# A change to a kernel

A Trainium2 kernel in Tile. Each change is traced through the code before it is run; then its result is given, and at the end why.

## The inputs

From the reference program:

~~~python
kernel_name = 'mk_gnn_ffn_d1_gnn_r8_071fa7'
~~~

The reference program's inputs, by name, type and shape:

~~~text
x: float32 [6250, 256]
src: int32 [100000]
dst: int32 [100000]
edge_attr_96: float32 [100000, 96]
L0_gnn_u: float32 [8, 64]
L0_gnn_W1: float32 [608, 1024]
L0_gnn_b1: float32 [1024]
L0_gnn_W2: float32 [1024, 256]
L0_gnn_b2: float32 [256]
L0_ffn_gate_w: float32 [256, 16]
L0_ffn_gate_b: float32 [16]
L0_ffn_w1: float32 [16, 256, 512]
L0_ffn_b1: float32 [16, 512]
L0_ffn_w2: float32 [16, 512, 256]
L0_ffn_b2: float32 [16, 256]
L0_ffn_gamma: float32 [256]
L0_ffn_beta: float32 [256]
~~~

## The kernel

This version passes the check below. Parts that the changes do not touch are left out, as marked.

~~~python
from contextlib import ExitStack
import concourse.bass as bass
import concourse.tile as tile
from concourse import mybir
from concourse.bass import IndirectOffsetOnAxis, ds
from concourse.masks import make_identity
from concourse._compat import with_exitstack
F32 = mybir.dt.float32
BF16 = mybir.dt.bfloat16
I32 = mybir.dt.int32
U32 = mybir.dt.uint32
AF = mybir.ActivationFunctionType
OP = mybir.AluOpType
AX = mybir.AxisListType
PSUM = bass.MemoryType.PSUM
DRAM = bass.MemoryType.DRAM
# ... lines 17 to 24 stand in the diff
FS = 5
SB = 256
NA = 14
# ... lines 28 to 34 stand in the diff
def kernel_body(
    ctx: ExitStack,
    tc: tile.TileContext,
    x: bass.AP,
    dst: bass.AP,
    edge: bass.AP,
    u: bass.AP,
    w1: bass.AP,
    b1: bass.AP,
# ... lines 44 to 52 left out
):
    nc = tc.nc
    N, D = x.shape
    E, EF = edge.shape
    GF = u.shape[1]
    HID = w1.shape[1]
    NE = gate_w.shape[1]
    NT = N // P
    EJ = E // P
    EP = P * RR
    DC = D // 128
    HC = HID // 128
    FF = 512
    FC = FF // 128
    W2O = DC * FF
    B1O = W2O + FC * D
    WROW = B1O + FC
# ... lines 70 to 83 stand in the diff
    y_d = dram.tile([2 * N, D], F32, name="y_d")
    def halves(o, i):
        return [(o[a:z], i[a:z]) for a, z in ((0, PA), (PA, P))]
    const = ctx.enter_context(tc.tile_pool(name="const", bufs=1))
    row_i = const.tile([128, 128], F32, name="row_i")
    nc.gpsimd.iota(row_i, pattern=[[1, 128]], base=0, channel_multiplier=0,
                   allow_small_or_imprecise_dtypes=True)
    part_i = const.tile([128, 1], F32, name="part_i")
    nc.gpsimd.iota(part_i, pattern=[[0, 1]], base=0, channel_multiplier=1,
                   allow_small_or_imprecise_dtypes=True)
    ident = const.tile([128, 128], F32, name="ident")
# ... lines 95 to 105 left out
    before = const.tile([128, 128], F32, name="before")
    eps_t = const.tile([P, 1], F32, name="eps_t")
    nc.vector.memset(eps_t, EPS)
    meta = ctx.enter_context(tc.tile_pool(name="meta", bufs=1))
    ne_n = meta.tile([P, NT], F32, name="ne_n")
    rc_n = meta.tile([P, NT], F32, name="rc_n")
# ... lines 112 to 115 left out
    cnt_f = meta.tile([P, NT], F32, name="cnt_f")
# ... lines 117 to 119 left out
    wgt = ctx.enter_context(tc.tile_pool(name="wgt", bufs=1))
    w1x = wgt.tile([128, DC, HID], F32, name="w1x")
    w1a = wgt.tile([EF, 3, HID], F32, name="w1a")
    w2s = wgt.tile([128, HC, D], F32, name="w2s")
    b1c = wgt.tile([128, HC], F32, name="b1c")
    c1 = wgt.tile([128, HC], F32, name="c1")
    u0 = wgt.tile([GF, 1], F32, name="u0")
    gws = wgt.tile([128, DC, NE], F32, name="gws")
    gbs = wgt.tile([P, NE], F32, name="gbs")
    b2b = wgt.tile([P, D], F32, name="b2b")
    fill = wgt.tile([128, DR], F32, name="fill")
# ... lines 131 to 135 left out
    rawp = edges.enter_context(tc.tile_pool(name="raw", bufs=2, side="right"))
# ... lines 137 to 142 left out
    def load_edges(i):
        c, s, n = chunks[i]
        e0, J = REG[c]
        raw = rawp.tile([P, RR, JS, EF], F32, name="raw")
        src = edge[e0:e0 + EP * J].rearrange("(p r j) f -> p r j f", p=P, j=J)
        for o, i_ in halves(raw[:, :, :n], src[:, :, s:s + n]):
            nc.sync.dma_start(o.rearrange("p r j f -> p r (j f)"), i_.rearrange("p r j f -> p r (j f)"))
        raws[i] = raw
    rwp = edges.enter_context(tc.tile_pool(name="rw", bufs=2, side="right"))
    ix = edges.enter_context(tc.tile_pool(name="ix", bufs=1, side="right"))
    chp = edges.enter_context(tc.tile_pool(name="ch", bufs=1, side="right"))
    banks = ctx.enter_context(ExitStack())
    eps = banks.enter_context(tc.tile_pool(name="eps", bufs=1, space=PSUM))
    mlp = ExitStack()
    ld = mlp.enter_context(tc.tile_pool(name="ld", bufs=2))
    ga = mlp.enter_context(tc.tile_pool(name="ga", bufs=4))
    wk = mlp.enter_context(tc.tile_pool(name="wk", bufs=2))
    htp = mlp.enter_context(tc.tile_pool(name="ht", bufs=HC + 1))
    gtp = mlp.enter_context(tc.tile_pool(name="gt", bufs=2))
    sm = mlp.enter_context(tc.tile_pool(name="sm", bufs=2))
    xrp = mlp.enter_context(tc.tile_pool(name="xr", bufs=1))
    pTp = banks.enter_context(tc.tile_pool(name="pT", bufs=2, space=PSUM))
    pHp = banks.enter_context(tc.tile_pool(name="pH", bufs=2, space=PSUM))
    pOp = banks.enter_context(tc.tile_pool(name="pO", bufs=2, space=PSUM))
    pGp = banks.enter_context(tc.tile_pool(name="pG", bufs=1, space=PSUM))
# ... lines 168 to 194 stand in the diff
        k3, b3 = (t[c].rearrange("p r j -> p (r j)") for t in (keep, bar))
        nc.vector.tensor_tensor(k3, di[:, 0:L], di[:, 1:L + 1], op=OP.is_equal)
        nc.vector.tensor_scalar(b3, k3, 2.0, -1.0, op0=OP.mult, op1=OP.add)
# ... lines 198 to 217 stand in the diff
        nc.vector.tensor_scalar(misfit, bad[0:1, :], 1.0, None, op0=OP.min)
        nc.vector.tensor_scalar(nf, bad, 0.0, None, op0=OP.is_equal)
    prevs = {}
    stored = [False] * len(JR)
# ... lines 222 to 228 stand in the diff
            rw = rwp.tile([P, RR, JS, 2 * EF], F32, name="rw")
            bcast = [P, RR, EF]
            for j in reversed(range(n)):
                x_j, su, mx = raw[:, :, j, :], rw[:, :, j, 0:EF], rw[:, :, j, EF:]
                if prev is None:
                    nc.scalar.copy(su, x_j)
                    nc.scalar.copy(mx, x_j)
                    prev = x_j, x_j
                else:
                    nc.vector.tensor_tensor(su, prev[0], keep[c][:, :, s + j, None].to_broadcast(bcast), op=OP.mult)
                    nc.vector.tensor_tensor(mx, prev[1], bar[c][:, :, s + j, None].to_broadcast(bcast), op=OP.min)
                    yield 1.9, False, None
                    nc.vector.tensor_tensor(su, su, x_j, op=OP.add)
                    nc.vector.tensor_tensor(mx, mx, x_j, op=OP.max)
                    prev = su, mx
                    if j:
                        yield 1.9, True, None
            prevs[c] = prev
            r0 = PAD + EP * sum(JR[:c])
            to = rows_d[r0:r0 + EP * J].rearrange("(p r j) f -> p r j f", p=P, j=J)
# ... lines 249 to 261 stand in the diff
    def for_pe(fn):
        deferred.append((clock[0], fn))
    def tell_pe(now=False):
        while deferred and (now or deferred[0][0] < clock[0]):
            deferred.pop(0)[1]()
            told[0] = -1 if now else clock[0]
    def edge_stream():
        parts, of = [], 0
        def next_part():
            for cost in parts.pop(0)():
                yield cost
            stored[of] = not parts
        def ready():
            return not deferred and (clock[0] < 0 or told[0] < clock[0])
        for cost, whole, end in steps():
            yield cost
            if whole and parts and ready():
                yield from next_part()
            if end is not None:
                while parts:
                    tell_pe(True)
# ... lines 283 to 292 stand in the diff
            yield from next_part()
    chain = [None]
    def chain_runs(c):
        prev = prevs.pop(c)
        ct = chp.tile([P, RR, 2 * EF], F32, name="ct")
        kb, kp, kb2 = (chp.tile([P, RR], F32, name=nm) for nm in ("kbar", "kp", "kbar2"))
        def over_runs():
            nc.vector.tensor_scalar(kb, kall[:, c], 2.0, -1.0, op0=OP.mult, op1=OP.add)
            nc.vector.tensor_scalar(kb, kb, BIG, None, op0=OP.mult)
# ... lines 302 to 307 left out
            for r in reversed(range(RR - 1)):
                to = ct[:, r, 0:EF], ct[:, r, EF:]
# ... lines 310 to 316 left out
            over_runs.pk = pk = eps.tile([EF, 3, P], F32, name="ps")
# ... lines 318 to 339 left out
            over_runs.pc = pc = eps.tile([P, 2 * EF], F32, name="ps")
            for h in range(2):
                nc.tensor.transpose(pc[:, h * EF:(h + 1) * EF], chain[0][:, h, 1:], ident[:EF, :EF])
        def to_runs():
            tmp = chp.tile([P, RR, EF], F32, name="tmp")
            for h, k, o0, o1 in ((0, kp, OP.mult, OP.add), (1, kb2, OP.min, OP.max)):
                cs = ct[:, :, h * EF:(h + 1) * EF]
                nc.vector.tensor_tensor(tmp, over_runs.pc[:, None, h * EF:(h + 1) * EF].to_broadcast([P, RR, EF]),
                                        k[:, :, None].to_broadcast([P, RR, EF]), op=o0)
                nc.vector.tensor_tensor(cs, cs, tmp, op=o1)
                yield 1.9
            nc.gpsimd.dma_start(carry_d[EP * c:EP * (c + 1)].rearrange("(p r) f -> p r f", p=P), ct)
        return [over_runs, over_partitions, to_runs]
# ... lines 353 to 359 stand in the diff
        nc.vector.tensor_tensor(dsx, ident[:100, None, :100].to_broadcast([100, QB, 100]),
                                dsf[:, :, None].to_broadcast([100, QB, 100]), op=OP.mult)
        ps_b = eps.tile([P, NBK], F32, name="ps")
        nc.tensor.matmul(ps_b, ones[:100, :P], dsx.rearrange("p q k -> p (q k)"), start=True, stop=True)
        nc.scalar.copy(b1r, ps_b)
    nhalf = ix.tile([P, NT], F32, name="nhalf")
    acc1 = ix.tile([P, NT], F32, name="acc1")
    acc2 = ix.tile([P, NT], F32, name="acc2")
    blk_f = ix.tile([P, NT], F32, name="blk_f")
    blk_i = ix.tile([P, NT], I32, name="blk_i")
    rp = ix.tile([P, NT + 1], F32, name="rp")
# ... lines 371 to 378 left out
        nc.vector.tensor_scalar(before, row_i, part_i, None, op0=OP.is_gt)
# ... lines 380 to 382 left out
    def node_cols(b):
        g0 = sum(IB[:b])
        return GRP[g0 + IB[b] - 1][0], GRP[g0][1]
    def find_block(t):
        junk = ix.tile([P, NBK], BF16, name="junk")
        nc.scalar.activation(junk, b1r, AF.Sign, scale=-1.0, bias=nhalf[:, t:t + 1], accum_out=acc1[:, t:t + 1])
    def take_blocks(a, z):
        cols = slice(a, z)
        nc.vector.tensor_scalar(blk_f[:, cols], acc1[:, cols], float(NBK), 0.5, op0=OP.add, op1=OP.mult)
        nc.vector.tensor_scalar(blk_f[:, cols], blk_f[:, cols], -1.0, 0.0, op0=OP.add, op1=OP.max)
        nc.vector.tensor_copy(blk_i[:, cols], blk_f[:, cols])
        for t in reversed(range(a, z)):
            gbs_[t] = ix.tile([P, KB], I32, name="gb", bufs=4)
            nc.gpsimd.indirect_dma_start(out=gbs_[t], out_offset=None, in_=dst_b,
                                         in_offset=IndirectOffsetOnAxis(ap=blk_i[:, t:t + 1], axis=0))
    gbs_ = {}
    def find_edge(t):
        junk = ix.tile([P, NBK], BF16, name="junk")
        nc.scalar.activation(junk[:, :KB], gbs_.pop(t), AF.Sign, scale=-1.0, bias=nhalf[:, t:t + 1],
                             accum_out=acc2[:, t:t + 1])
    ends = {}
    def bounds(b):
        a, z = node_cols(b)
        n = z - a
        cols = slice(a, z)
        nc.vector.tensor_scalar(rp[:, cols], acc2[:, cols], float(KB), 0.5, op0=OP.add, op1=OP.mult)
        nc.vector.scalar_tensor_tensor(rp[:, cols], blk_f[:, cols], float(KB), rp[:, cols], op0=OP.mult, op1=OP.add)
        ends[b] = ps_e = pGp.tile([P, GS * NE], F32, name="pg")
        nc.tensor.matmul(ps_e[:, :n], sh, rp[:, cols], start=True, stop=False)
        nc.tensor.matmul(ps_e[:, :n], wrap, rp[:, a + 1:z + 1], start=False, stop=True)
    def counts(b):
        a, z = node_cols(b)
        cols = slice(a, z)
        cnt = ix.tile([P, NT], F32, name="cnt")[:, 0:z - a]
        nc.vector.tensor_sub(cnt, ends[b], rp[:, cols])
        nc.vector.scalar_tensor_tensor(cnt, cnt, nf, cnt_f[:, cols], op0=OP.mult, op1=OP.add)
# ... lines 419 to 424 stand in the diff
        cols = slice(a, z)
        c = region[sum(IB[:b + 1]) - 1]
        def tmp(name, dt=F32):
            return ix.tile([P, NT], dt, name=name)[:, 0:n]
        end = tmp("end")
        nc.vector.tensor_copy(end, ends[b][:, :n])
        ends[b] = end
        f, e0, J, q0, m = tmp("f"), tmp("e0"), tmp("J"), tmp("q0"), tmp("m")
        nc.vector.tensor_scalar(f, rp[:, cols], float(E - 1), None, op0=OP.min)
        nc.vector.memset(e0, float(REG[0][0]))
        nc.vector.memset(J, float(JR[0]))
        nc.vector.memset(q0, 0.0)
        for k in range(1, c + 1):
            nc.vector.tensor_scalar(m, f, float(REG[k - 1][0]), None, op0=OP.is_lt)
            for t, d in ((e0, REG[k][0] - REG[k - 1][0]), (J, JR[k] - JR[k - 1]), (q0, EP)):
                nc.vector.scalar_tensor_tensor(t, m, float(d), t, op0=OP.mult, op1=OP.add)
        q, q_i, rj = tmp("q"), tmp("q_i", I32), tmp("rj")
        nc.vector.reciprocal(rj, J)
        nc.vector.tensor_sub(q, f, e0)
        nc.vector.scalar_tensor_tensor(q, q, 0.5, rj, op0=OP.add, op1=OP.mult)
        nc.vector.tensor_scalar(q, q, -0.5, None, op0=OP.add)
        nc.vector.tensor_copy(q_i, q)
        nc.vector.tensor_copy(q, q_i)
        nc.vector.tensor_scalar(q, q, 1.0, None, op0=OP.add)
        nc.vector.tensor_mul(m, q, J)
        nc.vector.tensor_add(m, m, e0)
        nc.vector.scalar_tensor_tensor(cross[:, cols], end, nf, m, op0=OP.mult, op1=OP.is_gt)
        nc.vector.tensor_scalar(gate_m[:, cols], cross[:, cols], 2.0, -1.0, op0=OP.mult, op1=OP.add)
        nc.vector.tensor_scalar(gate_m[:, cols], gate_m[:, cols], BIG, None, op0=OP.mult)
        nc.vector.tensor_scalar(m, q, float(EP), -2.0 * EP, op0=OP.is_equal, op1=OP.mult)
        nc.vector.tensor_add(q, q, m)
        nc.vector.tensor_add(q, q, q0)
        nc.vector.tensor_scalar(next_i[:, cols], q, nf, 0.0, op0=OP.mult, op1=OP.max)
        nc.vector.scalar_tensor_tensor(m, e0, -2.0, f, op0=OP.mult, op1=OP.add)
        nc.vector.scalar_tensor_tensor(m, J, float(-EP), m, op0=OP.mult, op1=OP.add)
        nc.vector.tensor_scalar(m, m, float(PAD + E), None, op0=OP.add)
        nc.vector.tensor_sub(m, m, node_i[:, cols])
        nc.vector.scalar_tensor_tensor(first_i[:, cols], m, nf, node_i[:, cols], op0=OP.mult, op1=OP.add)
    G = [{} for _ in GRP]
    def take_x(g):
        a, z = GRP[g]
        xt = ld.tile([P, GS, D], F32, name="xt", bufs=3)
        nc.sync.dma_start(xt[:, :z - a], x[a * P:z * P].rearrange("(i p) d -> p i d", p=P))
        G[g]["xt"] = xt
    def stats_x(g, half):
        a, z = GRP[g]
        n, xt = z - a, G[g]["xt"]
        if half == 0:
            G[g]["mv"] = sm.tile([P, GS, 2], F32, name="mva")
        for i in range(n)[half * 2:half * 2 + 2]:
            bs = sm.tile([P, 6], F32, name="bsa")
            nc.vector.bn_stats(bs, xt[:, i, :])
            nc.vector.bn_aggr(G[g]["mv"][:, i, :], bs)
    def root_x(g):
        n = GRP[g][1] - GRP[g][0]
        G[g]["rs"] = rs = sm.tile([P, GS], F32, name="rsa")
        nc.scalar.activation(rs[:, :n], G[g]["mv"][:, :n, 1], AF.Sqrt, bias=eps_t)
# ... lines 482 to 494 left out
    def keep_x(g):
        n = GRP[g][1] - GRP[g][0]
        xt = G[g]["xt"]
        for i in range(n):
            nc.scalar.activation(xt[:, i, :], xt[:, i, :], AF.Identity, scale=G[g]["rs1"][:, i:i + 1],
                                 bias=G[g]["nb"][:, i:i + 1])
        nc.gpsimd.tensor_tensor(xt[:, :n], xt[:, :n], b2b[:, None, :].to_broadcast([P, n, D]), op=OP.add)
    def take_edges(c, g, i):
        t = GRP[g][0] + i
        if i == 0:
            G[g]["at"] = ld.tile([P, GS, 2 * EF], F32, name="at")
            G[g]["a3"] = wk.tile([P, GS, EF], F32, name="a3")
        nc.gpsimd.indirect_dma_start(out=G[g]["at"][:, i, :], out_offset=None,
                                     in_=rows_d[0:PAD + EP * sum(JR[:c + 1]), :],
                                     in_offset=IndirectOffsetOnAxis(ap=first_i[:, t:t + 1], axis=0))
    def take_carry(c, g, i):
        t = GRP[g][0] + i
        cg = ga.tile([P, 2 * EF], F32, name="cg")
        nc.gpsimd.indirect_dma_start(out=cg, out_offset=None, in_=carry_d[0:EP * (c + 1), :],
                                     in_offset=IndirectOffsetOnAxis(ap=next_i[:, t:t + 1], axis=0))
        G[g].setdefault("cg", []).append(cg)
    def join_edges(g, i):
        t, gi, cg = GRP[g][0] + i, G[g]["at"][:, i, :], G[g]["cg"][i]
        nc.vector.scalar_tensor_tensor(gi[:, 0:EF], cg[:, 0:EF], cross[:, t:t + 1], gi[:, 0:EF],
                                       op0=OP.mult, op1=OP.add)
        nc.vector.scalar_tensor_tensor(gi[:, EF:], cg[:, EF:], gate_m[:, t:t + 1], gi[:, EF:],
                                       op0=OP.min, op1=OP.max)
    def mask_edges(g, i):
        t, gi = GRP[g][0] + i, G[g]["at"][:, i, :]
        nc.scalar.activation(gi, gi, AF.Copy, scale=ne_n[:, t:t + 1])
        nc.scalar.activation(G[g]["a3"][:, i, :], gi[:, 0:EF], AF.Copy, scale=rc_n[:, t:t + 1])
    def turn(g, k):
        n = GRP[g][1] - GRP[g][0]
        if "inT" not in G[g]:
            G[g]["inT"] = wk.tile([128, DC + 3, GS * P], F32, name="inT")
        rows_k = 128 if k < DC else EF
        pT = pTp.tile([128, GS * P], F32, name="pT")
        for i in range(n):
            if k < DC:
                src = G[g]["xn"][:, i, k * 128:(k + 1) * 128]
            else:
                src = G[g]["a3"][:, i, :] if k == DC + 2 else G[g]["at"][:, i, (k - DC) * EF:(k - DC + 1) * EF]
            nc.tensor.transpose(pT[:rows_k, i * P:(i + 1) * P], src, ident[:P, :P])
        nc.scalar.copy(G[g]["inT"][:rows_k, k, :n * P], pT[:rows_k, :n * P])
# ... lines 539 to 541 left out
        pH = pHp.tile([128, GS * P], F32, name="pH")
# ... lines 543 to 552 left out
    def output(g, i):
        pO = pOp.tile([P, D], F32, name="pO")
# ... lines 555 to 559 left out
        nc.vector.tensor_add(xt[:, i, :], G[g]["pO"][i], xt[:, i, :])
# ... lines 561 to 574 left out
    def norm_b(g):
        a, z = GRP[g]
        G[g]["xr"] = xr = xrp.tile([P, GS, 2, DR], F32, name="xr")
# ... lines 578 to 587 left out
            nc.tensor.transpose(pT[:, i * P:(i + 1) * P], G[g]["xr"][:, i, 0, k * 128:(k + 1) * 128], ident[:P, :P])
# ... lines 589 to 613 left out
        G[g]["mk"] = mk = gtp.tile([P, GS, 2, NE], F32, name="mk")
# ... lines 615 to 630 left out
        n, xr, mk, dv = z - a, G[g]["xr"], G[g]["mk"], G[g]["dv"]
# ... lines 632 to 653 left out
    MB = {"x1": 0}
    def open_experts():
# ... lines 656 to 659 left out
        for nm, bufs in (("tb", 1), ("wp", 3), ("xg", 4), ("bk", 3)):
            MB[nm] = pools.enter_context(tc.tile_pool(name=nm, bufs=bufs, side="right"))
# ... lines 662 to 696 left out
        nc.vector.tensor_scalar(full, full, float(NA), 0.0, op0=OP.add, op1=OP.max)
# ... lines 698 to 703 left out
        pe = eps.tile([1, 2, n], F32, name="ps")
# ... lines 705 to 731 left out
        nc.vector.scalar_tensor_tensor(skip, jc, float(SB), skip, op0=OP.mult, op1=OP.add)
        nc.vector.tensor_scalar(jc, jc, float(SB), q, op0=OP.mult, op1=OP.min)
# ... lines 734 to 738 left out
        ps = pGp.tile([128, n], F32, name="pg")
# ... lines 740 to 747 left out
        t0 = MB["x1"]
# ... lines 749 to 759 left out
    BL = [{} for _ in range(NB)]
# ... lines 761 to 770 left out
    def turn_block(b):
# ... lines 772 to 778 left out
        BL[b]["to"] = to_i = MB["xg"].tile([128, 2], I32, name="to_i")
# ... lines 780 to 786 left out
    def run_block(b, end):
        xT, wt, xb = (BL[b][nm] for nm in ("xT", "wt", "xb"))
        hb = MB["bk"].tile([128, FC, SB], F32, name="hb")
        pB = [pHp.tile([128, 2, SB], F32, name="pH") for _ in range(FC // 2)]
# ... lines 791 to 803 left out
        pY = pOp.tile([128, 2, D], F32, name="pO")
# ... lines 805 to 811 left out
        for h in range(2):
            nc.scalar.activation(yb[:, h, :], yb[:, h, :], AF.Copy, scale=xb[:, h, D:D + 1])
            d = nc.gpsimd.indirect_dma_start(out=y_d[:, :],
                                             out_offset=IndirectOffsetOnAxis(ap=BL[b]["to"][:, h:h + 1], axis=0),
# ... lines 816 to 818 left out
            nc.gpsimd.memset(gap, 0.0)
        if b + 3 < end:
            load_block(b + 3)
    tasks = []
    def at_slot(T, fn, *a, cost=0.0):
        tasks.append((T, len(tasks), fn, a, cost))
    stream = edge_stream()
    def edges_until(c):
        while not stored[c]:
            tell_pe(True)
            next(stream)
    def run_edges(us):
# ... lines 831 to 837 stand in the diff
            at_slot(B + m, hidden, g, m)
        for i in range(n):
            at_slot(B + HC + i, output, g, i)
    for g, (a, z) in enumerate(GRP):
        B, n = SLOTS * g, z - a
        if g:
            if g > 1:
                at_slot(B - 17, take_x, g)
                at_slot(B - 14, stats_x, g, 0, cost=1.2)
                at_slot(B - 13, stats_x, g, 1, cost=1.2)
            at_slot(B - 11, root_x, g)
# ... lines 849 to 860 stand in the diff
                at_slot(B - 3 + k - DC, turn, g, k)
        for i in range(n):
            at_slot(B + HC + 1 + i, residual, g, i, cost=1.1)
# ... lines 864 to 871 stand in the diff
        at_slot(B + SLOTS + 6, logits, g)
        at_slot(B + SLOTS + 7, choose, g, cost=2.2)
        at_slot(B + SLOTS + 8, rank, g, cost=1.3)
        at_slot(B + SLOTS + 9, rank_2, g)
        at_slot(B + SLOTS + 10, place, g, cost=1.5)
        for i in range(n):
            at_slot(B + SLOTS + 10 + i // 2, send, g, i)
    T = SLOTS * (NG - 3) + 21
# ... lines 880 to 883 left out
    for b in range(3):
        at_slot(T + 4 + b, load_block, b)
    T = SLOTS * (NG - 1) + HC + GRP[-1][1] - GRP[-1][0]
    at_slot(T, turn_block, 0)
    for b in range(NA):
        at_slot(T + 1.6 * b, run_block, b, NB)
    at_slot(T + 13, count_all)
    at_slot(T + 14, table_rest)
# ... lines 892 to 908 stand in the diff
        at_slot(T + 1, counts, b, cost=1.0)
    def fill_rows():
        nc.vector.memset(fill[:, D + 1:], float(2 * N))
        for h in range(SB // 128):
# ... lines 913 to 976 stand in the diff
        dst_v = dst.rearrange("(a b) -> a b", b=P)
        for lo in range(0, N, NC):
            acc = [wk.tile([128, DC + 3, GS * P], F32, name="inT").rearrange("p k n -> p (k n)")[:EF + 1] for _ in range(2)]
            nc.vector.memset(acc[0], 0.0)
            nc.vector.memset(acc[1], -BIG)
            with tc.For_i(0, EJ, 1) as i:
                nc.vector.memset(et[:, EF:], 1.0)
                nc.sync.dma_start(et[:, 0:EF], edge[ds(i * P, P), :])
# ... lines 985 to 996 left out
            for n0 in range(0, min(NC, N - lo), P):
                n = min(P, NC - n0, N - lo - n0)
                po = pOp.tile([P, D], F32, name="pO")
                for h in range(2):
                    nc.tensor.transpose(po[:n, h * (EF + 1):(h + 1) * (EF + 1)], acc[h][:, n0:n0 + n],
                                        ident[:EF + 1, :EF + 1])
                nc.scalar.copy(ob[:n].rearrange("p h f -> p (h f)"), po[:n, 0:2 * (EF + 1)])
                nc.sync.dma_start(rows_d[lo + n0:lo + n0 + n, :].rearrange("p (h f) -> p h f", h=2), ob[:n, :, 0:EF])
# ... lines 1005 to 1036 stand in the diff
        T, credit = 0, SLOT
        clock[0] = 0
        for slot, _, fn, args, cost in tasks:
            while slot > T:
                tell_pe()
                while credit > 0:
                    cost_e = next(stream, None)
# ... lines 1044 to 1050 stand in the diff
            fn(*args)
            credit -= cost
        for b in range(NA, NS):
            run_block(b, NS)
            if b % 3 == 0 and b // 3 - NA // 3 - 1 <= NT // FS:
                load_x1()
    with tc.If(nc.values_load(MB["more"][0:1, 0:1]) != 0):
# ... lines 1058 to 1066 left out
    with tc.tile_pool(name="yl", bufs=4) as yl, tc.tile_pool(name="ft", bufs=3) as ft, \
            tc.tile_pool(name="fm", bufs=FS + 2) as fm, tc.manual_schedule():
        ys, outs, sums = {}, {}, {}
        def load_y(t0):
            ys[t0] = [yl.tile([P, FS, D], F32, name="yk%d" % k) for k in range(2)]
# ... lines 1072 to 1085 left out
        def norm_y(t0):
# ... lines 1087 to 1090 left out
            outs[t0] = o = ft.tile([P, FS, D], F32, name="o")
# ... lines 1092 to 1099 left out
        for t0 in range(0, 3 * FS, FS):
            load_y(t0)
        for t0 in range(0, NT, FS):
# ... lines 1103 to 1109 left out
def kernel(x, src, dst, edge_attr_96, L0_gnn_u, L0_gnn_W1, L0_gnn_b1, L0_gnn_W2, L0_gnn_b2,
# ... lines 1111 to 1130 left out
    for name, a in given.items():
        a = _np.ascontiguousarray(a)
        arrays[f"in_{name}_dram"] = a
        args.append(nc.dram_tensor(f"in_{name}_dram", a.shape, _mybir.dt.from_np(a.dtype), kind="ExternalInput").ap())
    args.append(nc.dram_tensor("out_0_dram", _np.shape(x), _mybir.dt.float32, kind="ExternalOutput").ap())
# ... lines 1136 to 1139 left out
~~~

## The check

Each version is built for the chip and then run in the instruction-level simulator with its race detector on. The run must end, and the outputs must be finite and agree with the reference within bounds. A version can fail by a data race, a semaphore race, a deadlock, NaN or inf, wrong values, a read of memory that it has not written, or a refusal by the build. The simulator fills memory that was never written with NaN and refuses most reads of bytes that still belong to an earlier tile. Tile gives a tile its slot at its first write; tiles of one tag take their slots in the order in which the code first writes them, while other ready work may be reordered; a deadlock over slots is found when the kernel is built.

## Change 1, to the kernel above

~~~diff
--- before.py
+++ after.py
@@ -17,8 +17,10 @@
 P = 125
 PA = 80
 RR = 8
-JR = (5, 5, 5, 10, 11, 22, 28, 14)
-GR = (1, 1, 1, 2, 2, 3, 2, 1)
+GW = 2
+WE = 20
+JR = (6, 5, 5, 10, 21, 20, 28)
+GR = (1, 1, 1, 2, 3, 2, 1)
 JS = 3
 KB = 250
 GS = 4
@@ -28,7 +30,7 @@
 NS = 57
 SLOTS = 12
 SLOT = 4.6
-IB = (1, 2, 3, 3, 4)
+IB = (1, 1, 1, 2, 3, 5)
 BIG = 3.4028234663852886e38
 EPS = 1e-05
 @with_exitstack
@@ -70,14 +72,17 @@
     NB = (2 * N - NE) // SB + NE
     DR = D + 2
     NG = (NT + GS - 1) // GS
-    PAD = max(0, N - EP * JR[0])
-    REG = [(E - EP * sum(JR[:c + 1]), j) for c, j in enumerate(JR)]
-    GRP = [(max(0, NT - GS * (g + 1)), NT - GS * g) for g in range(NG)]
-    assert N == NT * P and E == EJ * P and EP * sum(JR) == E and NT % FS == 0 and sum(GR) == NG and sum(IB) == NG
+    PAD = N
+    ER = EP * sum(JR)
+    REG = [(ER - EP * sum(JR[:c + 1]), j) for c, j in enumerate(JR)]
+    N0 = NT - GS * (NG - 1)
+    GRP = [(GS * (NG - 1 - g), GS * (NG - 1 - g) + (GS if g else N0)) for g in range(NG)]
+    assert N == NT * P and E == EJ * P and ER % (E // 100) == 0 and NT % FS == 0 and GW + sum(GR) == NG and sum(IB) == NG
     assert NA <= -(-(2 * (N - P * GRP[-2][1]) - NE * (SB - 1)) // SB)
     assert NT <= GS * NE and wpack.shape[1] == WROW and D == DC * 128 and GF <= 128 and EF <= 128
+    assert N0 == 2 and GW == 2 and WE <= RR * JS and all(i == 1 for i in IB[:GW])
     dram = ctx.enter_context(tc.tile_pool(name="dram", bufs=1, space=DRAM))
-    rows_d = dram.tile([PAD + E, 2 * EF], F32, name="rows_d")
+    rows_d = dram.tile([PAD + ER, 2 * EF], F32, name="rows_d")
     carry_d = dram.tile([len(JR) * EP, 2 * EF], F32, name="carry_d")
     x1_d = dram.tile([N, D], F32, name="x1_d")
     xg_d = dram.tile([NE * N, DR], F32, name="xg_d")
@@ -168,27 +173,24 @@
     nf = ix.tile([P, 1], F32, name="nf")
     misfit = ix.tile([1, 1], I32, name="misfit")
     early = rwp.tile([P, RR, JS, 2 * EF], F32, name="rw").rearrange("p r j f -> p (r j f)")
-    ids100 = early[:100, 0:E // 100 + 1].bitcast(I32)
-    viol = early[:100, E // 100 + 1:2 * (E // 100) + 1]
+    L100 = E // 100
+    ids100 = early[:100, 0:L100 + WE].bitcast(I32)
+    viol = early[:100, L100 + WE:3 * L100 + WE].rearrange("p (h k) -> p h k", h=2)
     limit = ix.tile([100, 1], F32, name="limit")
+    low = ix.tile([100, 1], F32, name="low")
     dis = [ix.tile([P, RR * J + 1], I32, name="di%d" % c) for c, (e0, J) in enumerate(REG)]
     def load_all_ids():
-        L = E // 100
+        L = L100
         nc.vector.memset(ids100[:, L:], N)
-        src = bass.AP(tensor=dst.tensor, offset=dst.offset, ap=[[L, 100], [1, L + 1]])
+        src = bass.AP(tensor=dst.tensor, offset=dst.offset, ap=[[L, 100], [1, L + WE]])
         nc.scalar.dma_start(ids100[0:99], src[0:99])
         nc.scalar.dma_start(ids100[99:100, 0:L], src[99:100, 0:L])
     def load_ids(c):
         e0, J = REG[c]
         L, di = RR * J, dis[c]
         src = bass.AP(tensor=dst.tensor, offset=dst.offset + e0, ap=[[L, P], [1, L + 1]])
-        if c == 0:
-            nc.vector.memset(di[:, L:], N)
-            nc.scalar.dma_start(di[0:P - 1], src[0:P - 1])
-            nc.scalar.dma_start(di[P - 1:P, 0:L], src[P - 1:P, 0:L])
-        else:
-            for o, i in halves(di, src):
-                nc.sync.dma_start(o, i)
+        for o, i in halves(di, src):
+            nc.sync.dma_start(o, i)
     def mark_runs(c):
         J = JR[c]
         L, di = RR * J, dis[c]
@@ -198,20 +200,27 @@
         nc.vector.tensor_scalar(b3, b3, BIG, None, op0=OP.mult)
         nc.vector.tensor_reduce(kall[:, c], keep[c], AX.X, OP.min)
     def limits():
+        nc.vector.tensor_scalar(low, part_i[:100], float(ER // L100), float(P * GRP[GW - 1][0]), op0=OP.is_equal, op1=OP.mult)
         nc.vector.memset(limit, 2.0 * N)
         at_p = ix.tile([100, 1], F32, name="at_p")
         for c in range(len(JR) - 1):
-            lo, q = P * GRP[sum(GR[:c + 1]) - 1][0], REG[c][0] // (E // 100) - 1
-            assert REG[c][0] % (E // 100) == 0
+            lo, q = P * GRP[GW + sum(GR[:c + 1]) - 1][0], REG[c][0] // L100 - 1
+            assert REG[c][0] % L100 == 0
             nc.vector.tensor_scalar(at_p, part_i[:100], float(q), float(lo - 2 * N), op0=OP.is_equal, op1=OP.mult)
             nc.vector.tensor_add(limit, limit, at_p)
+    def check_order():
+        L = L100
+        nc.vector.tensor_tensor(viol[:, 0, :], ids100[:, 0:L], ids100[:, 1:L + 1], op=OP.is_gt)
+        nc.vector.tensor_tensor(viol[:, 1, :], ids100[:, 0:L], ids100[:, WE:L + WE], op=OP.is_equal)
+        nc.vector.scalar_tensor_tensor(viol[:, 1, :], ids100[:, 0:L], float(P * GRP[GW - 1][0]), viol[:, 1, :],
+                                       op0=OP.is_ge, op1=OP.mult)
     def check_fit():
-        L = E // 100
-        red = ix.tile([100, 2], F32, name="red")
-        nc.vector.tensor_tensor(viol, ids100[:, 0:L], ids100[:, 1:L + 1], op=OP.is_gt)
-        nc.vector.tensor_reduce(red[:, 0:1], viol, AX.X, OP.max)
+        L = L100
+        red = ix.tile([100, 3], F32, name="red")
+        nc.vector.tensor_reduce(red[:, 0:1], viol.rearrange("p h k -> p (h k)"), AX.X, OP.max)
         nc.vector.tensor_tensor(red[:, 1:2], ids100[:, L - 1:L], limit, op=OP.is_ge)
-        ps_v = eps.tile([P, 2], F32, name="ps")
+        nc.vector.tensor_tensor(red[:, 2:3], ids100[:, 0:1], low, op=OP.is_lt)
+        ps_v = eps.tile([P, 3], F32, name="ps")
         nc.tensor.matmul(ps_v, ones[:100, :P], red, start=True, stop=True)
         bad = ix.tile([P, 1], F32, name="bad")
         nc.vector.tensor_reduce(bad, ps_v, AX.X, OP.add)
@@ -222,7 +231,7 @@
     def steps():
         for i, (c, s, n) in enumerate(chunks):
             e0, J = REG[c]
-            if c and s + n == J:
+            if s + n == J:
                 mark_runs(c)
                 yield 1.5, False, None
             raw, prev = raws.pop(i), prevs.pop(c, None)
@@ -249,13 +258,11 @@
             for o, i_ in halves(to[:, :, s:s + n], rw[:, :, :n]):
                 nc.sync.dma_start(o.rearrange("p r j f -> p r (j f)"), i_.rearrange("p r j f -> p r (j f)"))
             if i + 2 < len(chunks):
-                (later.append if c == s == 0 else load_edges)(i + 2)
+                load_edges(i + 2)
                 c2, s2, n2 = chunks[i + 2]
                 if c2 and s2 + n2 == JR[c2]:
                     load_ids(c2)
             yield 1.9, True, c if s == 0 else None
-    later = []
-    between = []
     clock = [-1]
     told = [-1]
     deferred = []
@@ -283,10 +290,6 @@
                     yield from next_part()
                 parts, of = chain_runs(end), end
                 yield from next_part()
-                while end == 0 and parts:
-                    between.pop(0)()
-                    tell_pe(True)
-                    yield from next_part()
         while parts:
             while not ready():
                 yield None
@@ -353,7 +356,7 @@
     NBK = E // KB
     QB = NBK // 100
     dsf = ix.tile([100, QB], F32, name="dsf")
-    dsx = early[:100, 2 * (E // 100) + 1:2 * (E // 100) + 1 + QB * 100].rearrange("p (q k) -> p q k", k=100)
+    dsx = early[:100, 3 * L100 + WE:3 * L100 + WE + QB * 100].rearrange("p (q k) -> p q k", k=100)
     b1r = ix.tile([P, NBK], F32, name="b1r")
     def block_starts():
         nc.vector.tensor_copy(dsf, ids100[:, 0:E // 100].rearrange("p (q k) -> p q k", k=KB)[:, :, 0])
@@ -419,6 +422,61 @@
         nc.vector.tensor_scalar(ne_n[:, cols], cnt, 1.0, None, op0=OP.min)
         nc.vector.tensor_scalar(rc_n[:, cols], cnt, 1.0, None, op0=OP.max)
         nc.vector.reciprocal(rc_n[:, cols], rc_n[:, cols])
+        if b < GW:
+            nc.vector.tensor_scalar(nw[:, a - W0:z - W0], ne_n[:, cols], nf, None, op0=OP.mult)
+    W0 = GRP[GW - 1][0]
+    nw = ix.tile([P, NT - W0], F32, name="nw")
+    win_i = ix.tile([P, NT - W0], I32, name="win_i")
+    flat = edge.rearrange("e f -> (e f)")[:, None]
+    base = []
+    def index_windows(g):
+        a, z = GRP[g]
+        n = z - a
+        def tmp(name):
+            return ix.tile([P, NT], F32, name=name)[:, 0:n]
+        end, at_f, thr = tmp("end"), tmp("f"), tmp("m")
+        nc.vector.tensor_copy(end, ends[g][:, :n])
+        ends[g] = end
+        nc.vector.tensor_scalar(at_f, end, float(-WE), 0.0, op0=OP.add, op1=OP.max)
+        nc.vector.tensor_scalar(win_i[:, a - W0:z - W0], at_f, float(EF), None, op0=OP.mult)
+        nc.vector.tensor_sub(thr, rp[:, a:z], at_f)
+        G[g]["mk"] = mk = ix.tile([P, GS, 2, WE], F32, name="mk", bufs=2)
+        nc.vector.tensor_tensor(mk[:, :n, 0], row_i[:P, None, 0:WE].to_broadcast([P, n, WE]),
+                                thr[:, :, None].to_broadcast([P, n, WE]), op=OP.is_ge)
+        nc.vector.tensor_scalar(mk[:, :n, 1], mk[:, :n, 0], -1.0, BIG, op0=OP.add, op1=OP.mult)
+        G[g]["at"] = ld.tile([P, GS, 2 * EF], F32, name="at")
+        G[g]["a3"] = wk.tile([P, GS, EF], F32, name="a3")
+    def take_window(g, i, w):
+        j = GRP[g][0] - W0 + i
+        nc.gpsimd.indirect_dma_start(out=w.rearrange("p k f -> p (k f)"), out_offset=None, in_=flat,
+                                     in_offset=IndirectOffsetOnAxis(ap=win_i[:, j:j + 1], axis=0))
+        G[g].setdefault("win", []).append(w)
+    def cut_window(g, i, k0, k1):
+        for k in range(k0, k1):
+            w = G[g]["win"][i][:, k, :]
+            nc.scalar.activation(w, w, AF.Copy, scale=G[g]["mk"][:, i, 0, k:k + 1])
+    def cut_window_2(g, i, k0, k1):
+        w = G[g]["win"][i][:, k0:k1, :]
+        nc.vector.tensor_tensor(w, w, G[g]["mk"][:, i, 0, k0:k1, None].to_broadcast([P, k1 - k0, EF]), op=OP.mult)
+    def sum_window(g, i):
+        nc.vector.tensor_reduce(G[g]["at"][:, i, 0:EF], G[g]["win"][i].rearrange("p k f -> p f k"), AX.X, OP.add)
+    def sum_window_2(g, i):
+        G[g].setdefault("pw", []).append(pOp.tile([P, D], F32, name="pO")[:, 0:EF])
+        for k in range(WE):
+            nc.tensor.matmul(G[g]["pw"][i], ident[:P, :P], G[g]["win"][i][:, k, :], start=(k == 0), stop=(k == WE - 1))
+    def max_window(g, i):
+        w = G[g]["win"][i]
+        nc.vector.tensor_tensor(w, w, G[g]["mk"][:, i, 1, :, None].to_broadcast([P, WE, EF]), op=OP.add)
+        nc.vector.tensor_reduce(G[g]["at"][:, i, EF:], w.rearrange("p k f -> p f k"), AX.X, OP.max)
+    def mask_window(g, i):
+        t, gi = GRP[g][0] + i, G[g]["at"][:, i, :]
+        j = t - W0
+        parts = [(gi, gi, base[0][:, j, :])]
+        if "pw" in G[g]:
+            parts = [(gi[:, 0:EF], G[g]["pw"][i], base[0][:, j, 0:EF]), (gi[:, EF:], gi[:, EF:], base[0][:, j, EF:])]
+        for o, v, b in parts:
+            nc.vector.scalar_tensor_tensor(o, v, nw[:, j:j + 1], b, op0=OP.mult, op1=OP.add)
+        nc.scalar.activation(G[g]["a3"][:, i, :], gi[:, 0:EF], AF.Copy, scale=rc_n[:, t:t + 1])
     def index_nodes(b):
         a, z = node_cols(b)
         n = z - a
@@ -831,7 +889,7 @@
         while us > 0:
             tell_pe(True)
             us -= next(stream) or 0.0
-    region = [c for c, k in enumerate(GR) for _ in range(k)]
+    region = [None] * GW + [c for c, k in enumerate(GR) for _ in range(k)]
     for g, (a, z) in enumerate(GRP):
         B, n = SLOTS * g, z - a
         for m in range(HC):
@@ -849,12 +907,19 @@
             at_slot(B - 10, scale_x, g, cost=0.5)
             at_slot(B - 9, norm_x, g)
             for i in range(n):
-                at_slot(B - 9 + i // 2, take_edges, region[g], g, i)
-                at_slot(B - 9 + i // 2, take_carry, region[g], g, i)
+                if g >= GW:
+                    at_slot(B - 9 + i // 2, take_edges, region[g], g, i)
+                    at_slot(B - 9 + i // 2, take_carry, region[g], g, i)
+                else:
+                    for h in range(2):
+                        at_slot(max(0, B - 13 + 2 * i + h), cut_window, g, i, h * WE // 2, (h + 1) * WE // 2)
+                    at_slot(B - 11 + 2 * i, sum_window, g, i, cost=2.2)
+                    at_slot(B - 11 + 2 * i, max_window, g, i, cost=4.4)
+                    at_slot(B - 11 + 2 * i, mask_window, g, i, cost=0.4)
             at_slot(B - 7, keep_x, g)
             for k in range(DC):
                 at_slot(B - 6 + k, turn, g, k)
-            for i in range(n):
+            for i in range(n if g >= GW else 0):
                 at_slot(B - 6 + i // 2, join_edges, g, i, cost=0.6)
                 at_slot(B - 5 + i // 2, mask_edges, g, i)
             for k in range(DC, DC + 3):
@@ -864,8 +929,6 @@
         early = GS - n
         at_slot(B + SLOTS + 1 - early, root_b, g)
         at_slot(B + SLOTS + 2 - early, scale_b, g, cost=0.3)
-        if n < GS:
-            B += 1
         at_slot(B + SLOTS + 3, norm_b, g)
         for k in range(DC):
             at_slot(B + SLOTS + 4 + k, turn_b, g, k)
@@ -892,17 +955,15 @@
     at_slot(T + 15, table_rest_2)
     at_slot(T + 16, open_x1)
     assert 1.6 * (NA - 3) > 16
-    for b in range(1, len(IB)):
+    for b in range(GW, len(IB)):
         a, z = node_cols(b)
         U = max(0, SLOTS * (sum(IB[:b]) - 1) - 10 - (z - a))
         for i, t in enumerate(reversed(range(a, z))):
-            if b > 1:
-                at_slot(U + i, find_block, t)
-                at_slot(U + i + GS + 3, find_edge, t)
+            at_slot(U + i, find_block, t)
+            at_slot(U + i + GS + 3, find_edge, t)
         for t0 in range(z - GS, a - GS, -GS):
             t1 = t0 + GS
-            if b > 1:
-                at_slot(U + z - t1 + GS, take_blocks, max(t0, a), t1, cost=0.5)
+            at_slot(U + z - t1 + GS, take_blocks, max(t0, a), t1, cost=0.5)
         T = max(0, SLOTS * sum(IB[:b]) - 12)
         at_slot(T, bounds, b, cost=0.4)
         at_slot(T + 1, index_nodes, b, cost=4.0)
@@ -913,64 +974,58 @@
             nc.gpsimd.dma_start(xg_d.rearrange("(e n) d -> n e d", n=N)[h * 128:(h + 1) * 128],
                                 fill[:, None, :].to_broadcast([128, NE, DR]))
     at_slot(7, fill_rows)
-    def bulk_1():
-        nc.gpsimd.dma_start(w1x, w1[0:D].rearrange("(k p) h -> p k h", p=128))
-        nc.gpsimd.dma_start(w1a, w1[D:D + 3 * EF].rearrange("(k p) h -> p k h", p=EF))
-        G[0]["w1u"] = w1u = xrp.tile([P, GS, 2, DR], F32, name="xr").rearrange("p i k d -> p (i k d)")[:GF, 0:HID]
+    def loads_1():
+        take_x(0)
+        nc.sync.dma_start(w1x, w1[0:D].rearrange("(k p) h -> p k h", p=128))
+        nc.sync.dma_start(w1a, w1[D:D + 3 * EF].rearrange("(k p) h -> p k h", p=EF))
+        take_x(1)
+        load_ids(0)
+    def loads_2():
         nc.gpsimd.dma_start(w1u, w1[D + 3 * EF:D + 3 * EF + GF])
         nc.gpsimd.dma_start(u0, u[0:1].rearrange("a g -> g a"))
         nc.gpsimd.dma_start(b1c, b1.rearrange("(k p) -> p k", p=128))
-        nc.gpsimd.dma_start(b2b, bass.AP(tensor=b2.tensor, offset=b2.offset, ap=[[0, P], [1, D]]))
-    def bulk_2():
-        nc.gpsimd.dma_start(w2s, w2.rearrange("(k p) d -> p k d", p=128))
-        nc.gpsimd.dma_start(gws, gate_w.rearrange("(k p) e -> p k e", p=128))
-        nc.gpsimd.dma_start(gbs, bass.AP(tensor=gate_b.tensor, offset=gate_b.offset, ap=[[0, P], [1, NE]]))
-    def between_1():
-        index_nodes(0)
-        for i in range(GS):
-            take_edges(0, 0, i)
-    def between_2():
-        stats_x(0, 0)
-        stats_x(0, 1)
-        root_x(0)
-    between += [between_1, between_2]
-    a, z = node_cols(0)
-    a1, z1 = node_cols(1)
+    def loads_3():
+        nc.sync.dma_start(w2s, w2.rearrange("(k p) d -> p k d", p=128))
+        nc.sync.dma_start(b2b, bass.AP(tensor=b2.tensor, offset=b2.offset, ap=[[0, P], [1, D]]))
+        nc.sync.dma_start(gws, gate_w.rearrange("(k p) e -> p k e", p=128))
+        nc.sync.dma_start(gbs, bass.AP(tensor=gate_b.tensor, offset=gate_b.offset, ap=[[0, P], [1, NE]]))
+    a, z = GRP[0]
+    a1, z1 = GRP[1]
+    base.append(xrp.tile([P, GS, 2, DR], F32, name="xr").rearrange("p i k d -> p (i k d)")[:, 0:(NT - W0) * 2 * EF]
+                .rearrange("p (t f) -> p t f", f=2 * EF))
+    w1u = chp.tile([P, RR, 2 * EF], F32, name="ct").rearrange("p r f -> p (r f)")[:GF, 0:HID]
     with tc.manual_schedule():
         load_all_ids()
-        load_edges(0)
-        load_ids(0)
-        nc.vector.memset(fill, 0.0)
-        if PAD:
-            nc.scalar.dma_start(rows_d[0:PAD].rearrange("(i p) f -> p i f", p=P),
-                                fill[:P, None, 0:2 * EF].to_broadcast([P, PAD // P, 2 * EF]))
-        load_edges(1)
-        take_x(0)
+        loads_1()
+        nc.gpsimd.memset(base[0], 0.0)
+        loads_2()
         more_constants()
         limits()
         nc.scalar.copy(gap, eps_t[0:1])
-        mark_runs(0)
+        nc.vector.memset(fill, 0.0)
         block_starts()
+        check_order()
         for t in reversed(range(a, z)):
             find_block(t)
-        run_edges(3.0)
         take_blocks(a, z)
-        run_edges(3.0)
+        for t in reversed(range(a1, z1)):
+            find_block(t)
         check_fit()
+        take_blocks(z1 - 2, z1)
+        stats_x(0, 0)
         for t in reversed(range(a, z)):
             find_edge(t)
-        for t in reversed(range(a1, z1)):
-            find_block(t)
-        bulk_1()
-        run_edges(7.5)
         bounds(0)
-        take_blocks(z1 - GS, z1)
-        edges_until(0)
+        index_windows(0)
+        for i in range(z - a):
+            take_window(0, i, rawp.tile([P, RR, JS, EF], F32, name="raw").rearrange("p r j f -> p (r j) f")[:, 0:WE])
+        take_blocks(a1, z1 - 2)
+        root_x(0)
         scale_x(0)
         norm_x(0)
     with tc.If(nc.values_load(misfit[0:1, 0:1]) != 0):
         NC = (DC + 3) * GS * P - 1
-        space = ld.tile([P, GS, 2 * EF], F32, name="at").rearrange("p i f -> p (i f)")
+        space = chp.tile([P, RR, EF], F32, name="tmp").rearrange("p r f -> p (r f)")
         et, ob = space[:, 0:EF + 1], space[:, P:P + 2 * (EF + 1)].rearrange("p (h f) -> p h f", h=2)
         far, df = space[0:1, P:2 * P], space[0:1, 3 * P:4 * P]
         dt_ = space[0:1, 4 * P:5 * P].bitcast(I32)
@@ -1005,32 +1060,42 @@
                 for t in range((lo + n0) // P, (lo + n0 + n - 1) // P + 1):
                     q0, q1 = max(lo + n0, t * P), min(lo + n0 + n, (t + 1) * P)
                     nc.sync.dma_start(cnt_f[q0 - t * P:q1 - t * P, t:t + 1], ob[q0 - lo - n0:q1 - lo - n0, 0, EF:])
+        nc.sync.dma_start(base[0], rows_d[W0 * P:NT * P].rearrange("(i p) f -> p i f", p=P))
+        nc.vector.tensor_scalar(nw, cnt_f[:, W0:], 1.0, None, op0=OP.min)
+        for t in range(NT - W0):
+            nc.vector.tensor_scalar(base[0][:, t, :], base[0][:, t, :], nw[:, t:t + 1], None, op0=OP.mult)
     with tc.manual_schedule():
         counts(0)
-        for i in range(GS):
-            take_carry(0, 0, i)
-        load_edges(later.pop())
-        take_x(1)
-        bulk_2()
+        for k in range(DC):
+            turn(0, k)
+        loads_3()
+        for t in reversed(range(a1, z1)):
+            find_edge(t)
+        for i in range(z - a):
+            cut_window_2(0, i, WE // 2, WE)
+            cut_window(0, i, 0, WE // 2)
+            sum_window_2(0, i)
+            if i == 0:
+                bounds(1)
+        index_windows(1)
+        for h in range(2):
+            rw = rwp.tile([P, RR, JS, 2 * EF], F32, name="rw").rearrange("p r j f -> p (r j f)")
+            pair = rw.rearrange("p (h k f) -> p h k f", h=2, f=EF)
+            for i in range(2):
+                take_window(1, 2 * h + i, pair[:, i, 0:WE])
+        for i in range(z - a):
+            max_window(0, i)
+            mask_window(0, i)
         ps_u = eps.tile([128, HC], F32, name="ps")
         for m in range(HC):
-            nc.tensor.matmul(ps_u[:, m:m + 1], G[0]["w1u"][:, m * 128:(m + 1) * 128], u0, start=True, stop=True)
+            nc.tensor.matmul(ps_u[:, m:m + 1], w1u[:, m * 128:(m + 1) * 128], u0, start=True, stop=True)
         nc.vector.tensor_add(c1, ps_u, b1c)
-        for k in range(DC):
+        counts(1)
+        for k in range(DC, DC + 3):
             turn(0, k)
         keep_x(0)
-        run_edges(3.0)
-        for i in range(GS):
-            run_edges(1.5)
-            join_edges(0, i)
-            mask_edges(0, i)
-        for k in range(DC, DC + 3):
-            turn(0, k)
-        for t in reversed(range(z1 - GS, z1)):
-            find_edge(t)
-        take_blocks(a1, z1 - GS)
-        for t in reversed(range(a1, z1 - GS)):
-            find_edge(t)
+        load_edges(0)
+        load_edges(1)
         stats_x(1, 0)
         stats_x(1, 1)
         tasks.sort(key=lambda t: t[:2])
@@ -1044,7 +1109,8 @@
                     if cost_e is None:
                         break
                     credit -= cost_e
-                T, credit = T + 1, min(credit, 0.0) + SLOT
+                g = min(T // SLOTS, NG - 1)
+                T, credit = T + 1, min(credit, 0.0) + SLOT * (GRP[g][1] - GRP[g][0]) / GS
                 clock[0] = T
             if fn is take_edges:
                 edges_until(args[0])
~~~

### Trace

1. Hunks in order.
- Constants: JR sums to 95, GR to 11, and GW=2, WE=20, IB=(1,1,1,2,3,5).
- Setup: PAD=N, ER, REG, GRP, and `rows_d` now [PAD+ER, 2*EF].
- `early` (tag rw) is carved differently: ids100, a two-part viol, dsx. `low` is new.
- `load_ids` and `mark_runs` treat region 0 like the others. `limits`, `check_order` and `check_fit` change.
- `steps` and `edge_stream` lose `later` and `between`.
- The window functions are new (tags end, f, m, mk, at, a3, pO).
- Task slots change for g<GW, and the find/bounds tasks start at b=2.
- The startup is rewritten: base in tag xr, w1u in tag ct, windows in tags raw and rw. The misfit branch fills `base`. The credit per slot changes.

2. Sizes. The old sums give NG=13 and E=100000 (EP=1000, sum 100). NT%5==0 gives NT=50, N=6250. N0=50-48=2. GRP is (48,50), (44,48), (40,44), ..., (0,4). GW+sum(GR)=2+11=13 and sum(IB)=13. ER=95000, a multiple of 1000. The printed assertions on these hold.

3. `early`, with EF=96 taken from the argument name, has 8*3*192=4608 floats. ids100 takes 0..1020, viol 1020..3020, dsx 3020..3420 (NBK=400, QB=4). The shifted compare reads ids100[:, 20:1020], which is inside. Row 98 of the DMA reads up to element 99020. Row 99's tail comes from the memset. All of it is written.

4. `load_ids(0)`: e0=89000, L=48, the last element read is 89000+124*48+48=95000, in bounds. Its loader runs in `loads_1`, ahead of `mark_runs(0)` in the stream. That closes it.

5. Window arithmetic. at_f=max(end-20,0), thr=start-at_f, and the mask keeps k>=thr. An empty node has thr=20, mask all 0, max=-BIG, then times nw=0: finite. A node with more than 20 edges sets viol part 1 and takes the fallback. Sound.

6. Small tags.
- gb has bufs=4. `take_blocks(48,50)` and `take_blocks(46,48)` fill four, and two `find_edge` calls free slots before (44,46).
- pg has bufs=1. `index_windows(0)` copies ends[0] out before `bounds(1)`.
- `end` is rewritten by `index_windows(1)` after `counts(0)` was issued.
- xr: `base` is last read by `mask_window(1,3)` at slot 7, and `norm_b(0)` comes at slot 15.
- raw: windows of group 0 are last read in `max_window(0, i)`, before `load_edges(0)`.
- pO: `pw` tiles are read by `mask_window(0, i)` before any `output`.
No cycle appears in these.

7. Tag rw, bufs=2. Is a slot free when the edge stream needs one? First writes in order: `early` (#0), the two startup tiles for group 1's windows (#1, #2), then the stream's tiles (#3 on). `early` is last read before `take_window(1, ...)`. Tile #1 holds windows i=0,1 and #2 holds i=2,3, so both slots are occupied once they are written.

8. When are #1 and #2 finished? For g=1, B=12. `cut_window` runs from slot max(0,-1+2i+h). `sum_window`, `max_window` and `mask_window` are at B-11+2i = 1, 3, 5, 7. The last reads of #1 are in `max_window(1,1)` at slot 3, and of #2 in `max_window(1,3)` at slot 7.

9. When does the stream first write #3? `T, credit = 0, SLOT` gives credit 4.6. Tasks at slot 0 (hidden, find_block, cut_window, in the printed calls) carry no cost. The first task at slot 1 enters `while credit > 0: cost_e = next(stream, None)`.
- Pull 1: `mark_runs(0)`, cost 1.5, credit 3.1.
- Pull 2: `rw = rwp.tile(...)`, then `nc.scalar.copy(su, x_j)` and `nc.scalar.copy(mx, x_j)`, then at the next j the Vector `mult` and `min` into rw. Credit 1.2.
- Pull 3: `add` and `max`, credit -0.7.
All of this is emitted before any `sum_window(1, ...)` or `max_window(1, ...)`. The lower credit, SLOT*2/4, only applies from T=1 on.

10. Does another line release a slot sooner? G[1]["win"] keeps both tiles in use, and a release depends on all accessors. The code is inside `with tc.manual_schedule()`, so the emitted order is taken as the queue order. The ScalarE copy waits for the release of #1 or #2. The Vector `mult` of pull 2 reads `keep` and `prev` and writes the same rw tile #3, so it needs the slot as well. `max_window(1,0)` and `max_window(1,1)` stand behind it on the same Vector queue. The Trainium skill's PSUM page states that ScalarE and VectorE queues are strict FIFO, so the later reads cannot pass. The cycle is: #3 waits for #1's release, that waits for max_window(1,1), and that waits behind writes to #3. #2's release is later still.

11. Was this present before? The old startup ran the stream with only `early` holding rw, and had no rw tile whose readers came in later tasks. The cycle is new.

12. Remaining place: `index_nodes`. The stream stores edge f of region c at row PAD+ER-2*e0-EP*J+f, from r0=PAD+EP*sum(JR[:c]). The unchanged line still adds `float(PAD + E)`, 5000 rows too many. For region 0 (e0=89000, J=6) it gives PAD+f-84000, while the view `rows_d[0:PAD + EP * sum(JR[:c + 1])]` ends at PAD+6000. An f of 90000 or more lands outside the view, unless a misfit sets nf=0. This second fault belongs to the run, at `take_edges` for g=2, slot 15.

13. `low`: partition 95 requires dst[95000] >= 5500, else fallback. Consistent with ER.

14. Ranking. The rw cycle follows from emitted order and is met when the build assigns slots. The row offset would appear only in simulation, as an out-of-bounds or unwritten read. If the scheduler could let the window reads pass the stream, the second fault would be met first. The forecast is a deadlock over the two rw slots.

Verdict before the run: it deadlocks (chance of passing: 4 in 100).

### Result

The version deadlocked.

~~~text
DeadlockException: Deadlock detected!
Tile rw_1204 (needed by I-1207, InstTensorTensor from kernel.py::247) is waiting for a slot of tag 'rw' (without tag= or offset=, a tile's tag is its name) of pool 'rw' (bufs=2); all of that tag's slots are held by rw_1095, rw_1102.
Tile pH_1263 (needed by I-1264, InstMatmult from kernel.py::604) is waiting for a slot of tag 'pH' (without tag= or offset=, a tile's tag is its name) of pool 'pH' (bufs=2); all of that tag's slots are held by pH_1211, pH_1238.
If the tiles on a line above must be live at the same time, raise bufs= for their tag or give some of them another tag.
  line 1202, in kernel: with _tile.TileContext(nc) as tc:
~~~

## Trying a fix

Steps 7 to 10 found this fault: rw_1095 and rw_1102 are the window tiles, and rw_1204 is the stream's. The pH wait is likely a consequence. A repair must hold back the stream until slot 7's readers are emitted. Step 12's row base and the clamp need ER.

~~~diff
--- before.py
+++ after.py
@@ -489,5 +489,5 @@
         ends[b] = end
         f, e0, J, q0, m = tmp("f"), tmp("e0"), tmp("J"), tmp("q0"), tmp("m")
-        nc.vector.tensor_scalar(f, rp[:, cols], float(E - 1), None, op0=OP.min)
+        nc.vector.tensor_scalar(f, rp[:, cols], float(ER - 1), None, op0=OP.min)
         nc.vector.memset(e0, float(REG[0][0]))
         nc.vector.memset(J, float(JR[0]))
@@ -516,5 +516,5 @@
         nc.vector.scalar_tensor_tensor(m, e0, -2.0, f, op0=OP.mult, op1=OP.add)
         nc.vector.scalar_tensor_tensor(m, J, float(-EP), m, op0=OP.mult, op1=OP.add)
-        nc.vector.tensor_scalar(m, m, float(PAD + E), None, op0=OP.add)
+        nc.vector.tensor_scalar(m, m, float(PAD + ER), None, op0=OP.add)
         nc.vector.tensor_sub(m, m, node_i[:, cols])
         nc.vector.scalar_tensor_tensor(first_i[:, cols], m, nf, node_i[:, cols], op0=OP.mult, op1=OP.add)
@@ -1105,5 +1105,5 @@
             while slot > T:
                 tell_pe()
-                while credit > 0:
+                while credit > 0 and T > 6:
                     cost_e = next(stream, None)
                     if cost_e is None:
~~~

The slot loop can now pull the stream at T=7 at the earliest, after `max_window(1, 3)`, so every reader of both window tiles precedes its rw writes. `edges_until` still completes region 0 before `take_edges` at slot 15. No space is added. With ER, a region 0 row is PAD+f-89000, inside its view. The later stream may expose another slot order, and the left-out lines may hide a second fault, but nothing printed shows either. Chance of passing: 70 in 100.

The patched version was refused by the build.

~~~text
StopIteration: 
  line 1203, in kernel: kernel_body(tc, *args)
  line 1116, in kernel_body: edges_until(args[0])
  line 887, in edges_until: next(stream)
~~~

### A second try, on top of the first

The run shows the rw deadlock no longer reported, but the build stops earlier, while code is being emitted, so that cure is not yet proven. Holding the stream until T=7 made it later, and `edges_until` now pulls its end. `next_part` sets `stored[of] = not parts` only after the last `yield 1.9` of `to_runs`, past the `carry_d` store. For the last region, c=6, the same resume then leaves `while parts` and the generator returns. So `next(stream)` raises StopIteration although `stored[6]` has just become True. No earlier region can end the stream. The slot loop avoids this with `next(stream, None)`. The repair must accept the normal end in `edges_until` too; its loop test then stops. `run_edges` has no printed call left.

~~~diff
--- before.py
+++ after.py
@@ -885,5 +885,5 @@
         while not stored[c]:
             tell_pe(True)
-            next(stream)
+            next(stream, None)
     def run_edges(us):
         while us > 0:
~~~

The final resume emits the carry store, sets `stored[6]` and returns None, so `edges_until(6)` ends before `take_edges` is emitted. The default hides no unfinished region, because parts are emptied before the generator can return. No tile is added. The remaining risk is the slot pass and the simulator, which this version now reaches: a later stream may meet expert pools or single-buffer tags in left-out lines, and the window gathers have not yet been simulated. Chance of passing: 71 in 100.

The patched version passed the check.

The run confirms that the patched version builds and passes; it was not run on a chip. The patch cures the deadlock and gives up the stream's three pulls at T=0. More bufs for `rw`, if space allows, would be another place, so the first try's "must hold back the stream" is too strict. The two `ER` edits were not tested alone. The first try's "nothing printed shows either" is false: the printed `next(stream)` without a default showed the second stop. Region 6 is inferred from the code, not from the message.

## Why change 1 failed

A write in an in-order queue cannot wait for a slot that only reads behind it in that queue can free. The slot rule comes from Tile's first-write rule, and the emission order comes from the code. Before the change, no startup `rw` tile had its readers in later tasks.

The runs showed a second fault. A Python generator that sets its last flag and then returns raises StopIteration in that same `next` call, so a caller that waits for the flag and may itself pull the end must accept that end, by a default or by catching the exception. `edges_until` was safe as long as the slot loop, which has that default, pulled the end.

On a chip. The build stops while the instructions are being ordered, so no program exists and nothing reaches a chip.

The trace in hindsight. Steps 7 to 10 decided it and hold. The first result settles the doubt of steps 10 and 14: neither the scheduler nor a release frees a slot sooner. It also adds a `pH` line that the trace did not predict.

Step 12's second fault was never reported by a run, since the unpatched version stopped in the build and both tries already carried its repair. By the code, `float(PAD + E)` is 5000 rows above the storing formula, and the patched version adds `PAD + ER`. The trace did not look at how the stream ends inside `edges_until`. Change 1 itself had already taken the stream's pulls out of the startup and lowered the credit of slots 1 to 12. The name-based guess EF=96 in step 3 affects only sizes.

To carry over. When a change parks tiles in a tag that a background stream also uses, and their last readers are later scheduled tasks, compare the slot of the last read with the first pull of the stream that writes that tag, counting bufs. When the cure delays the stream, check as well every place that may now pull its end.
